# A change to a kernel

A Trainium2 kernel in Tile. Each change is traced through the code before it is run; then its result is given, and at the end why.

## The inputs

The reference program's inputs, by name, type and shape:

~~~text
x: float32 [32, 128, 2048]
cond_128: float32 [32, 128]
fside_S_0: float32 [128]
L0_cond_W0: float32 [128, 128]
L0_cond_b0: float32 [128]
L0_cond_W1: float32 [128, 128]
L0_cond_b1: float32 [128]
L0_cond_W2: float32 [128, 8]
L0_cond_b2: float32 [8]
L0_cond_weight: float32 [8, 128, 128, 1]
L0_cond_bias_k: float32 [8, 128]
L0_ffn_W: float32 [2048, 2048]
L0_ffn_bias: float32 [2048]
L0_ffn_A: float32 [16, 16, 2048]
L0_ffn_Bf: float32 [16, 2048, 16]
L0_ffn_coeffs: float32 [16]
L0_ffn_scales: float32 [16]
L1_cond_weight: float32 [128, 32, 9]
L1_cond_c_weight: float32 [128, 128]
L1_ffn_up: float32 [16, 128, 512]
L1_ffn_down: float32 [16, 512, 128]
L1_ffn_perm: int32 [2048]
~~~

## The kernel

This version passes the check below.

~~~python
from contextlib import ExitStack
import concourse.bass as bass
import concourse.tile as tile
from concourse import mybir
from concourse.masks import make_identity
from concourse._compat import with_exitstack
FP = mybir.dt.float32
I32 = mybir.dt.int32
AF = mybir.ActivationFunctionType
ALU = mybir.AluOpType
AX = mybir.AxisListType
PSUM = bass.MemoryType.PSUM
DRAM = bass.MemoryType.DRAM
P = 128
B = 32
L = 2048
QW = 512
KEXP = 8
GR = 4
GC = 32
TAPS = 9
NPH = 4
NK = 4
NM = QW // NK
NQ = QW // 2
NCH = L // P
NH = 16
MC = 4
GB = 4
NG = B // GB
GT = GB * P
SLOTS = 24
SMALLS = (
    ("cond", B), ("W0", P), ("b0", 1), ("W1", P), ("b1", 1), ("W2", KEXP), ("b2", KEXP),
    ("bias_k", KEXP), ("cw", GR * P), ("fside", GR),
)
ROUNDS = ("P1", "P2", "P6", "P7", "P5", "P3", "P4")
THIRD = ("P2", "P6", "P7", "P5", "P3")
SKIP = ()
@with_exitstack
def adaln_ffn_kernel(
    ctx: ExitStack,
    tc: tile.TileContext,
    x: bass.AP,
    xT: bass.AP,
    smalls: bass.AP,
    mixT: bass.AP,
    WT: bass.AP,
    fbias: bass.AP,
    A: bass.AP,
    BfT: bass.AP,
    coeffs: bass.AP,
    toep: bass.AP,
    ffw: bass.AP,
    perm: bass.AP,
    out: bass.AP,
):
    nc = tc.nc
    dram = ctx.enter_context(tc.tile_pool(name="dram", bufs=1, space=DRAM))
    const = ctx.enter_context(tc.tile_pool(name="const", bufs=1))
    agp = ctx.enter_context(tc.tile_pool(name="agp", bufs=2))
    big = ctx.enter_context(tc.tile_pool(name="big", bufs=SLOTS))
    psum = ctx.enter_context(tc.tile_pool(name="psum", bufs=1, space=PSUM))
    banks = [psum.tile([P, QW], FP, name=f"bank{i}", tag=f"bank{i}") for i in range(8)]
    def slot(name, shape=(P, L)):
        return big.tile(list(shape), FP, name=name, tag="s")
    def bank():
        return banks.pop(0)
    def done(*ps):
        banks.extend(ps)
    def halves(t):
        return [t[:, r * NQ : (r + 1) * NQ] for r in range(2)]
    def scratch(name, shape=(P, L)):
        return dram.tile(list(shape), FP, name=name, tag=name)
    hx_d = [scratch(f"hx_d{g}", (L, 2, GT)) for g in range(NG)]
    wb_d = {
        (kh, oh, kc): scratch(f"wb_d{kh}{oh}{kc}")
        for kh in range(2) for oh in range(2) for kc in range(4)
    }
    t2_d = {kc: scratch(f"t2_d{kc}") for kc in range(4)}
    t3_d = {kc: scratch(f"t3_d{kc}") for kc in range(4)}
    w1_d = scratch("w1_d", (1, L))
    red_d = scratch("red_d", (P, L // GC))
    tw_d = scratch("tw_d")
    te_d = scratch("te_d", (P, KEXP * P))
    ag_d = [scratch(f"ag_d{i}") for i in range(B // NCH)]
    part_d = {
        (n, g): scratch(f"{n}_d{g}")
        for n in ("s1", "s2", "s3", "p1", "u1", "u2", "u3", "c00", "c01", "c10", "c11")
        for g in range(NG)
    }
    ident = const.tile([B, B], FP, name="ident", tag="ident")
    make_identity(nc, ident)
    mix = const.tile([P, KEXP, P], FP, name="mix", tag="mix")
    att_bc = const.tile([P, B * KEXP], FP, name="att_bc", tag="att_bc")
    aggb = const.tile([P, B], FP, name="aggb", tag="aggb")
    ctxb = const.tile([P, GR, B], FP, name="ctxb", tag="ctxb")
    ctx34 = const.tile([P, GR, B], FP, name="ctx34", tag="ctx34")
    pos = const.tile([P, NH], I32, name="pos", tag="pos")
    row = const.tile([P, NH], I32, name="row", tag="row")
    orow = const.tile([P, NG, NH], I32, name="orow", tag="orow")
    wsc = const.tile([P, 2], FP, name="wsc", tag="wsc")
    cs = const.tile([P, 4], FP, name="cs", tag="cs")
    a_sb = [slot(f"a_sb{h}", (P, 2, 2, 4, P)) for h in range(2)]
    bf_sb = [slot(f"bf_sb{h}", (P, 2, 2, QW)) for h in range(2)]
    def a_load(h, k0, k1):
        for ki in range(2):
            i0 = (2 * h + ki) * QW
            nc.sync.dma_start(
                a_sb[h][:, :, ki, k0:k1].rearrange("p c k i -> p c (k i)"),
                A[:, :, i0 + k0 * P : i0 + k1 * P],
            )
    def a_scale(h, k0, k1):
        for c in range(2):
            cols = a_sb[h][:, c, :, k0:k1]
            nc.vector.tensor_scalar(cols, cols, wsc[:, c : c + 1], None, ALU.mult)
    def b_load(h, q, o0=0, n=QW):
        i0 = (2 * h + q) * QW + o0
        nc.sync.dma_start(bf_sb[h][:, :, q, o0 : o0 + n], BfT[:, :, i0 : i0 + n])
    def warm_up():
        t = slot("warm", (P, QW))
        nc.vector.memset(t, 0.0)
        pw = bank()
        for _ in range(2):
            nc.tensor.matmul(pw, lhsT=t[:, 0:P], rhs=t, start=True, stop=True)
        done(pw)
    wsum = slot("wsum", (P, 2, 2, QW))
    def w_load(kh, oh, kc):
        t = slot(f"w_{kh}{oh}{kc}", (P, 2, 2, QW))
        nc.sync.dma_start(t.rearrange("p k o c -> p (k o c)"), WT[kh, oh, kc])
        return t
    def w_store(k, t):
        nc.gpsimd.dma_start(wb_d[k], t.rearrange("p k o c -> p (k o c)"))
    def w_make(k, t, between=lambda: None):
        kh, oh, kc = k
        for oi in range(2):
            for ki in range(2):
                pw = bank()
                n = QW // 2 if k == (0, 0, 0) and oi == 0 else QW
                for o0 in range(0, QW, n):
                    for c in range(2):
                        nc.tensor.matmul(
                            pw[:, o0 : o0 + n], lhsT=a_sb[kh][:, c, ki, kc],
                            rhs=bf_sb[oh][:, c, oi, o0 : o0 + n], start=(c == 0), stop=(c == 1),
                        )
                nc.vector.tensor_tensor(t[:, ki, oi], pw, t[:, ki, oi], ALU.add)
                done(pw)
                between()
        w_store(k, t)
    def a_combine(kh, tt):
        s = slot(f"sa_{kh}", (P, 4, 4, P))
        x11, x12, x21, x22 = (a_sb[kh][:, c, ki] for ki in range(2) for c in range(2))
        tt(s[:, 0], x21, x22, ALU.add)
        tt(s[:, 1], s[:, 0], x11, ALU.subtract)
        tt(s[:, 2], x11, x21, ALU.subtract)
        tt(s[:, 3], x12, s[:, 1], ALU.subtract)
        return {
            "P1": x11, "P2": x12, "P3": s[:, 3], "P4": x22,
            "P5": s[:, 0], "P6": s[:, 1], "P7": s[:, 2],
        }
    def b_combine(oh, tt):
        t = slot(f"tb_{oh}", (P, 4, QW))
        b11, b12, b21, b22 = (bf_sb[oh][:, c, oi] for c in range(2) for oi in range(2))
        parts = [
            (t[:, 0], b12, b11), (t[:, 1], b22, t[:, 0]), (t[:, 2], b22, b12), (t[:, 3], b21, t[:, 1])
        ]
        def part():
            if parts:
                tt(*parts.pop(0), ALU.subtract)
        return part, {
            "P1": b11, "P2": b21, "P3": b22, "P4": t[:, 3],
            "P5": t[:, 0], "P6": t[:, 1], "P7": t[:, 2],
        }
    def w_make_two(ks, ts, sa, tb):
        pxs, pys, pzs = ([bank() for _ in ks] for _ in range(3))
        def product(n, ps, first, last, ki, oi):
            for (_, _, kc), p, t in zip(ks, ps, ts):
                nc.tensor.matmul(
                    p, lhsT=sa[n][:, kc], rhs=tb[n], start=first, stop=last, skip_group_check=True
                )
                nc.vector.tensor_tensor(t[:, ki, oi], p, t[:, ki, oi], ALU.add)
        product("P1", pxs, True, False, 0, 0)
        product("P2", pzs, True, True, 0, 0)
        done(*pzs)
        product("P6", pxs, False, False, 0, 1)
        product("P5", pys, True, False, 1, 1)
        product("P7", pxs, False, False, 1, 1)
        product("P3", pys, False, True, 0, 1)
        done(*pys)
        product("P4", pxs, False, True, 1, 0)
        done(*pxs)
        for k, t in zip(ks, ts):
            w_store(k, t)
    def row_sums(oh, t):
        for ki in range(2):
            nc.vector.tensor_tensor(wsum[:, oh], wsum[:, oh], t[:, ki], ALU.add)
    def inner_weights(name, ts, between=lambda kc: None):
        t1, t2, t4 = (slot(f"{name}_t{k}", (P, 4, QW)) for k in (1, 2, 4))
        tt = nc.gpsimd.tensor_tensor
        for kc, t in enumerate(ts):
            between(kc)
            b11, b12, b21, b22 = (t[:, ki, oi] for ki in range(2) for oi in range(2))
            tt(t1[:, kc], b12, b11, ALU.subtract)
            tt(t2[:, kc], b22, t1[:, kc], ALU.subtract)
            tt(t4[:, kc], b21, t2[:, kc], ALU.subtract)
        for t in ts:
            tt(t[:, 0, 1], t[:, 1, 1], t[:, 0, 1], ALU.subtract)
        return {
            "t4": t4,
            "P1": [t[:, 0, 0] for t in ts], "P2": [t[:, 1, 0] for t in ts],
            "P3": [t[:, 1, 1] for t in ts], "P7": [t[:, 0, 1] for t in ts],
            "P4": [t4[:, kc] for kc in range(4)], "P5": [t1[:, kc] for kc in range(4)],
            "P6": [t2[:, kc] for kc in range(4)],
        }
    def x_load(g, tp, kh):
        t = slot(f"xt_{g}{tp}{kh}", (P, 2, 2, QW))
        nc.sync.dma_start(t.rearrange("p k s c -> p (k s c)"), xT[g, tp, kh])
        return t
    def part_load(n, g, shape=(P, 2, 2, QW)):
        t = slot(f"{n}_{g}", shape)
        nc.sync.dma_start(t.rearrange("p k s c -> p (k s c)"), part_d[n, g])
        return t
    def part_store(n, g, t, eng=nc.gpsimd):
        eng.dma_start(part_d[n, g], t.rearrange("p k s c -> p (k s c)"))
    def pieces(out, a, b, op):
        for i in range(2):
            for j in range(2):
                nc.gpsimd.tensor_tensor(out[:, i, j], a[:, i, j], b[:, i, j], op)
    def x_loads(r, g):
        return {
            "P1": lambda: [x_load(g, 0, 0)],
            "P2": lambda: [x_load(g, 0, 1)],
            "P6": lambda: [x_load(g, 1, 0), x_load(g, 1, 1), x_load(g, 0, 0)],
            "P7": lambda: [part_load("s3", g)] if g > 1 else [x_load(g, 0, 0), x_load(g, 1, 0)],
            "P5": lambda: [part_load("s1", g)],
            "P4": lambda: [x_load(g, 1, 1)],
            "P3": lambda: [x_load(g, 0, 1), part_load("s2", g)],
        }[r]()
    def x_combine(r, g, ts):
        a = ts[0]
        tt = nc.gpsimd.tensor_tensor
        if r == "P6":
            b, c, a = ts
            pieces(b, b, c, ALU.add)
            part_store("s1", g, b, nc.scalar)
            pieces(a, b, a, ALU.subtract)
            part_store("s2", g, a, nc.scalar)
        elif len(ts) > 1:
            pieces(a, a, ts[1], ALU.subtract)
        xa[steps.index((r, g))] = a
        s = slot(f"s_{r}{g}", (P, 4, QW))
        a11, a12, a21, a22 = a[:, 0, 0], a[:, 1, 0], a[:, 0, 1], a[:, 1, 1]
        tt(s[:, 0], a21, a22, ALU.add)
        tt(s[:, 1], s[:, 0], a11, ALU.subtract)
        tt(s[:, 2], a11, a21, ALU.subtract)
        tt(s[:, 3], a12, s[:, 1], ALU.subtract)
        return {
            "P1": a11, "P2": a12, "P3": s[:, 3], "P4": a22,
            "P5": s[:, 0], "P6": s[:, 1], "P7": s[:, 2],
        }
    xa = {}
    ADDED = {
        "P1": [(None, "p1")],
        "P2": [("p1", "c00")],
        "P6": [("p1", "u1")],
        "P7": [("u1", "u2")],
        "P5": [("u1", "u3"), ("u2", "c11")],
        "P4": [("u2", "c10")],
        "P3": [("u3", "c01")],
    }
    def multiply(r, g, lhs, rhs, olds, between):
        px, py, pz = bank(), bank(), bank()
        accs = olds if olds[0] is not None else [slot(f"m_{r}{g}", (P, 2, 2, QW))]
        fresh = set()
        def add(si, oi, ps):
            for acc in accs:
                to = acc[:, si, oi]
                if olds[0] is not None or (si, oi) in fresh:
                    nc.vector.tensor_tensor(to, ps, to, ALU.add)
                else:
                    nc.scalar.copy(to, ps)
            fresh.add((si, oi))
        def product(k, ps, first, last):
            for kc in range(4):
                nc.tensor.matmul(
                    ps, lhsT=lhs[k][:, bass.ts(kc, P)], rhs=rhs[k][kc],
                    start=first and kc == 0, stop=last and kc == 3, skip_group_check=True,
                )
        product("P1", px, True, False)
        add(0, 0, px)
        between(0)
        product("P2", pz, True, True)
        add(0, 0, pz)
        done(pz)
        between(1)
        product("P6", px, False, False)
        add(0, 1, px)
        between(2)
        product("P5", py, True, False)
        add(1, 1, py)
        between(3)
        product("P7", px, False, False)
        add(1, 1, px)
        between(4)
        product("P3", py, False, True)
        add(0, 1, py)
        done(py)
        between(5)
        product("P4", px, False, True)
        add(1, 0, px)
        done(px)
        for (_, new), acc in zip(ADDED[r], accs):
            part_store(new, g, acc, nc.sync)
    def third_weights(name, rhs):
        ops, quarters = [], []
        for i, k in enumerate(("P2", "P4")):
            t = slot(f"{name}_q{i}", (P, 4, 2, NQ))
            q = {"P1": [], "P2": [], "P3": [], "P4": [], "P5": [], "P6": [], "P7": []}
            for kc in range(2):
                (r11, r12), (r21, r22) = (halves(rhs[k][2 * h + kc]) for h in range(2))
                for n, r in zip(q, (r11, r21, r22, t[:, 3, kc], t[:, 0, kc], t[:, 1, kc], t[:, 2, kc])):
                    q[n].append(r)
                if i == 0:
                    tt = nc.gpsimd.tensor_tensor
                    tt(t[:, 0, kc], r12, r11, ALU.subtract)
                    tt(t[:, 1, kc], r22, t[:, 0, kc], ALU.subtract)
                    tt(t[:, 2, kc], r22, r12, ALU.subtract)
                    tt(t[:, 3, kc], r21, t[:, 1, kc], ALU.subtract)
            quarters.append(q)
        (r11, r12), (r21, r22) = (
            [rhs["t4"][:, 2 * h : 2 * h + 2, n * NQ : (n + 1) * NQ] for n in range(2)]
            for h in range(2)
        )
        ops = [
            (t[:, 0], r12, r11), (t[:, 1], r22, t[:, 0]), (t[:, 2], r22, r12), (t[:, 3], r21, t[:, 1])
        ]
        return quarters, ops
    def in_pair(r, g):
        return r in THIRD and (r, g // 2) not in SKIP
    def third_inputs(i, eng):
        (x11, x12), (x21, x22) = (
            [xa[n][:, 1, :, h * NQ : (h + 1) * NQ] for h in range(2)] for n in (i, i + 1)
        )
        tt = eng.tensor_tensor
        t = slot(f"sq_{i}", (P, 4, 2, NQ))
        tt(t[:, 0], x21, x22, ALU.add)
        tt(t[:, 1], t[:, 0], x11, ALU.subtract)
        tt(t[:, 2], x11, x21, ALU.subtract)
        tt(t[:, 3], x12, t[:, 1], ALU.subtract)
        return {
            "P1": x11, "P2": x12, "P3": t[:, 3], "P4": x22,
            "P5": t[:, 0], "P6": t[:, 1], "P7": t[:, 2],
        }
    def multiply_third(r, g, lhs, rhs, olds, between, quarters, sq):
        px, py = bank(), bank()
        if sq:
            qx, qy, qz = bank(), bank(), bank()
            both = [held.pop(), olds]
        def add(si, oi, ps):
            for acc in olds:
                nc.vector.tensor_tensor(acc[:, si, oi], ps, acc[:, si, oi], ALU.add)
        def product(k, ps, first, last):
            for kc in range(4):
                nc.tensor.matmul(
                    ps, lhsT=lhs[k][:, bass.ts(kc, P)], rhs=rhs[k][kc],
                    start=first and kc == 0, stop=last and kc == 3, skip_group_check=True,
                )
        def quarter(k, ps, first, last, *to):
            if not sq:
                return
            for i, out in enumerate(halves(ps)):
                for kc in range(2):
                    nc.tensor.matmul(
                        out, lhsT=sq[k][:, i, bass.ts(kc, P)], rhs=quarters[i][k][kc],
                        start=first and i == 0 and kc == 0, stop=last and i == 1 and kc == 1,
                        skip_group_check=True,
                    )
            for b, h in to:
                for acc in both[b]:
                    part = acc[:, :, 0, h * NQ : (h + 1) * NQ]
                    nc.vector.tensor_tensor(
                        part, ps.rearrange("p (s n) -> p s n", s=2), part, ALU.add
                    )
        product("P1", px, True, False)
        add(0, 0, px)
        between(0)
        quarter("P1", qx if sq else None, True, False, (0, 0))
        quarter("P2", qz if sq else None, True, True, (0, 0))
        if sq:
            done(qz)
        product("P5", py, True, False)
        add(1, 1, py)
        between(1)
        quarter("P6", qx if sq else None, False, False, (0, 1))
        quarter("P5", qy if sq else None, True, False, (1, 1))
        product("P6", px, False, False)
        add(0, 1, px)
        between(2)
        quarter("P7", qx if sq else None, False, False, (1, 1))
        quarter("P3", qy if sq else None, False, True, (0, 1))
        if sq:
            done(qy)
        product("P3", py, False, True)
        add(0, 1, py)
        done(py)
        between(3)
        quarter("P4", qx if sq else None, False, True, (1, 0))
        if sq:
            done(qx)
        product("P7", px, False, True)
        add(1, 1, px)
        add(1, 0, px)
        done(px)
        between(4)
        between(5)
        if not sq:
            held.append(olds)
            return
        for b, accs in enumerate(both):
            for (_, new), acc in zip(ADDED[r], accs):
                part_store(new, g - 1 + b, acc, nc.sync)
    held = []
    def outer_weights(r, kc):
        def get(d):
            t = slot(f"wo_{r}{kc}", (P, 2, 2, QW))
            nc.sync.dma_start(t.rearrange("p k o c -> p (k o c)"), d)
            return t
        def w(kh, oh):
            return wb_d[kh, oh, kc]
        srcs = {
            "P6": [w(1, 1), w(0, 1), w(0, 0)],
            "P7": [t3_d[kc]],
            "P5": [w(0, 1), w(0, 0)],
            "P4": [w(1, 0), t2_d[kc]],
            "P3": [w(1, 1)],
        }[r]
        ts = [get(d) for d in srcs]
        def combine():
            def keep(d, t):
                nc.scalar.dma_start(d[kc], t.rearrange("p k o c -> p (k o c)"))
            if len(ts) > 1:
                pieces(ts[0], ts[0], ts[1], ALU.subtract)
            if len(ts) > 2:
                keep(t3_d, ts[0])
                pieces(ts[2], ts[0], ts[2], ALU.add)
                keep(t2_d, ts[2])
            return ts[-1 if len(ts) > 2 else 0]
        return combine
    ags = {}
    late, ins, pms, xgs, x1ts, va, vb, hts, open_ = {}, {}, {}, {}, {}, {}, {}, {}, {}
    def mixed_kernel(b, ks):
        if ks[0] == 0:
            ags[b] = agp.tile([P, P], FP, name=f"ags_{b}", tag="ag")
        ag = ags[b]
        for k in ks:
            att = att_bc[:, b * KEXP + k : b * KEXP + k + 1]
            if k == 0:
                nc.vector.tensor_scalar(ag, mix[:, 0], att, None, ALU.mult)
            else:
                nc.vector.scalar_tensor_tensor(ag, mix[:, k], att, ag, ALU.mult, ALU.add)
        if ks[-1] == KEXP - 1:
            nc.scalar.dma_start(ag_d[b // NCH][:, bass.ts(b % NCH, P)], ags.pop(b))
    def mix_loads(b):
        g, tp, s = b // GB, b % GB // 2, b % 2
        ag = agp.tile([P, P], FP, name=f"agl_{b}", tag="ag")
        nc.sync.dma_start(ag, ag_d[b // NCH][:, bass.ts(b % NCH, P)])
        u = slot(f"u_{b}", (P, NPH, QW))
        for oh in range(2):
            nc.sync.dma_start(
                u[:, 2 * oh : 2 * oh + 2].rearrange("p o c -> p (o c)"),
                part_d[f"c{tp}{oh}", g][:, s * 1024 : (s + 1) * 1024],
            )
        xt = slot(f"x_{b}", (P, NPH, QW))
        nc.sync.dma_start(xt.rearrange("p f n -> p (f n)"), x[b])
        ins[b] = u, xt, ag
    def mix_bias(b):
        xt = ins[b][1]
        for f in range(NPH):
            nc.gpsimd.tensor_tensor(xt[:, f], xt[:, f], late["fb"][:, f], ALU.add)
    def mix_begin(b):
        pms[b] = [bank() for f in range(NPH)]
        for f, pm in enumerate(pms[b]):
            nc.scalar.mul(pm, late["w1"][:, f], aggb[:, b : b + 1])
    def mix_work(b):
        u, xt, ag = ins.pop(b)
        c, j = divmod(b, 2)
        if j == 0:
            xgs[c] = [slot(f"xg_{c}_{i}", (P, 2, 2, QW)) for i in range(2)]
        for f, pm in enumerate(pms.pop(b)):
            nc.tensor.matmul(
                pm, lhsT=ag, rhs=u[:, f], start=False, stop=True, skip_group_check=True
            )
            nc.vector.tensor_tensor(xt[:, f], pm, xt[:, f], ALU.add)
            done(pm)
            for i in range(2):
                nc.sync.dma_start(
                    xgs[c][i][f * GC : (f + 1) * GC, :, j], xt[i * 2 * GC : (i + 1) * 2 * GC, f]
                )
    def store(c, o, h, t):
        g, j = c // 2, c % 2
        nc.sync.dma_start(
            hx_d[g][:, o, j * 2 * P : (j + 1) * 2 * P].rearrange(
                "(p h s) t -> p h s t", h=2, s=2 * NM // GC
            )[:, h],
            t.rearrange("p k s j r c -> p (k s) (j r c)"),
        )
    def rows_tile(name):
        return slot(name, (P, 2, NM // GC, 2, GR, GC))
    def rows(t, k, i, v):
        for r in range(2):
            nc.vector.transpose(
                t[:, k, :, :, 2 * i + r].rearrange("p s j c -> p j s c"),
                v[:, r].rearrange("p j (s c) -> p j s c", c=GC),
            )
    def residual_rows(c, j, h):
        if j == 0:
            x1ts[c, h] = rows_tile(f"x1t_{c}{h}")
        t = x1ts[c, h]
        for k in range(2):
            for i in range(2):
                n0 = (2 * h + k) * NM
                nc.vector.transpose(
                    t[:, k, :, j, 2 * i : 2 * i + 2].rearrange("p s r c -> p r s c"),
                    xgs[c][i][:, :, j, n0 : n0 + NM].rearrange("p r (s c) -> p r s c", c=GC),
                )
        if j == 1:
            store(c, 1, h, x1ts.pop((c, h)))
    def conv_inputs(c, i, part):
        xg = xgs[c][i].rearrange("p r j n -> p (r j) n")
        d = [xg[:, :, k * NM : (k + 1) * NM] for k in range(NK)]
        tt, stt = nc.vector.tensor_tensor, nc.vector.scalar_tensor_tensor
        low, high = xg[:, :, 0 : 2 * NM], xg[:, :, 2 * NM : 4 * NM]
        if i == 0 and part == 0:
            vb[c] = slot(f"vb_{c}", (P, 2, 2, 4 * NM))
        if part < 2:
            if part == 0:
                va[c, i] = slot(f"va_{c}{i}", (P, 4, 4 * NM))
            v = [va[c, i][:, q].rearrange("p (r m) -> p r m", r=4) for q in range(4)]
            oes = [
                vb[c][:, h].rearrange("p q (r m) -> p (q r m)", r=4).rearrange(
                    "p (r k m) -> p r (k m)", r=4, k=2
                )
                for h in (1 - i, i)
            ]
            (o0, e0), (o1, e1) = ((t[:, :, 0:NM], t[:, :, NM : 2 * NM]) for t in oes)
            if part == 0:
                stt(oes[0], low, -4.0, high, ALU.mult, ALU.add)
                tt(v[0], e0, o0, ALU.add)
                tt(oes[1], high, low, ALU.subtract)
                stt(v[2], o1, 2.0, e1, ALU.mult, ALU.add)
            else:
                tt(v[1], e0, o0, ALU.subtract)
                stt(v[3], o1, -2.0, e1, ALU.mult, ALU.add)
        else:
            v0, v5 = (vb[c][:, i, q].rearrange("p (r m) -> p r m", r=4) for q in range(2))
            stt(v0, d[1], -5.0, d[3], ALU.mult, ALU.add)
            stt(v5, d[2], -1.25, d[0], ALU.mult, ALU.add)
            w0, w5 = v0[:, :, 1:NM], v5[:, :, 0 : NM - 1]
            stt(w0, d[3][:, :, 0 : NM - 1], 4.0, w0, ALU.mult, ALU.add)
            stt(w5, d[0][:, :, 1:NM], 0.25, w5, ALU.mult, ALU.add)
    def conv_product(ps, k, i, v, first, last):
        for r, (out, rhs) in enumerate(zip(halves(ps), halves(v))):
            w = late["tw"][:, k - 1] if 1 <= k <= 4 else late["te"][:, k // 5]
            nc.tensor.matmul(
                out, lhsT=w[:, 2 * i + r], rhs=rhs,
                start=first and r == 0, stop=last and r == 1, skip_group_check=True,
            )
    def biased(out, ps, c, i, bias, scale):
        for r in range(2):
            for j in range(2):
                part = slice((2 * r + j) * NM, (2 * r + j + 1) * NM)
                b = 2 * c + j
                nc.scalar.activation(
                    out[:, part], ps[:, part], AF.Identity,
                    bias=bias[:, 2 * i + r, b : b + 1], scale=scale,
                )
    def conv_tile(c, i, name):
        return agp.tile([P, QW], FP, name=f"{name}_{c}{i}", tag=name, bufs=1)
    def conv_begin(c, i):
        px, py = bank(), bank()
        v = va[c, i]
        conv_product(px, 1, i, v[:, 0], True, False)
        conv_product(py, 3, i, v[:, 2], True, False)
        q, s = conv_tile(c, i, "cq"), conv_tile(c, i, "cs")
        biased(q, px, c, i, ctxb, 2.0)
        nc.scalar.mul(s, py, 2.0)
        open_[c, i] = px, py, q, s
    def conv_middle(c, i):
        px, py, q, s = open_[c, i]
        v = va[c, i]
        conv_product(px, 2, i, v[:, 1], False, False)
        conv_product(py, 4, i, v[:, 3], False, True)
        r = conv_tile(c, i, "cr")
        biased(r, py, c, i, ctxb, 2.0)
        nc.vector.tensor_tensor(q, q, px, ALU.subtract)
        nc.vector.tensor_tensor(s, s, py, ALU.subtract)
        nc.vector.tensor_tensor(v[:, 2], px, r, ALU.add)
        done(py)
        open_[c, i] = px, q, s, r
    def conv_end(c, i):
        px, q, s, r = open_.pop((c, i))
        y = va[c, i]
        pd = bank()
        conv_product(pd, 5, i, vb[c][:, i, 1], True, True)
        conv_product(px, 0, i, vb[c][:, i, 0], False, True)
        stt = nc.vector.scalar_tensor_tensor
        nc.vector.tensor_tensor(y[:, 1], q, s, ALU.add)
        stt(q, s, 4.0, q, ALU.mult, ALU.add)
        nc.vector.tensor_tensor(y[:, 3], pd, q, ALU.add)
        biased(y[:, 0], px, c, i, ctx34, 1.0)
        done(pd, px)
        stt(y[:, 0], r, 0.25, y[:, 0], ALU.mult, ALU.add)
    def conv_rows(c, i):
        if i == 0:
            hts[c] = [rows_tile(f"ht_{c}{h}") for h in range(2)]
        y = va.pop((c, i))
        for k in (1, 2, 3, 0):
            rows(hts[c][k // 2], k % 2, i, y[:, k].rearrange("p (r j m) -> p r j m", r=2, j=2))
        if i == 1:
            for h, t in enumerate(hts.pop(c)):
                store(c, 0, h, t)
    def stage(k, f):
        for c in range(B // 2):
            n = k - (8 * c - 21)
            if -2 <= n <= 9:
                f(c, n)
    def stage_first(c, n):
        if n in (-2, 1):
            mix_loads(2 * c + (n == 1))
        if n in (-1, 2):
            mix_bias(2 * c + (n == 2))
    def stage_second(c, n):
        if n in (6, 9):
            conv_middle(c, int(n == 9))
        if n in (5, 8):
            conv_inputs(c, int(n == 8), 1)
        if n in (0, 2):
            mix_begin(2 * c + n // 2)
    def stage_third(k):
        stage(k, third_products)
        stage(k, third_rest)
    def third_products(c, n):
        if n in (5, 8):
            conv_begin(c, int(n == 8))
        if n in (6, 9):
            conv_end(c, int(n == 9))
        if n in (0, 2):
            mix_work(2 * c + n // 2)
    def third_rest(c, n):
        if n in (6, 9):
            conv_rows(c, int(n == 9))
        if n == 3:
            residual_rows(c, 0, 0)
            residual_rows(c, 0, 1)
        if n in (4, 5, 7, 8):
            conv_inputs(c, int(n > 5), 2 * (n in (5, 8)))
        if n in (4, 5):
            residual_rows(c, 1, n - 4)
        if n == 8:
            xgs.pop(c)
    ws = []
    t_ring, gl_ring = [], []
    def rings():
        for i in range(3):
            t = slot(f"t_{i}", (P, 2, 2, GT))
            t_ring.extend(t[:, j] for j in range(2))
        for i in range(2):
            t = slot(f"gl_{i}", (P, MC, GT))
            gl_ring.extend(t[:, m] for m in range(MC))
    def gather(g, h, t):
        nc.gpsimd.indirect_dma_start(
            out=t.rearrange("p k t -> p (k t)"), out_offset=None,
            in_=hx_d[g].rearrange("l k t -> l (k t)"),
            in_offset=bass.IndirectOffsetOnAxis(ap=row[:, h : h + 1], axis=0),
        )
    def gather_two(k):
        for i in range(2):
            ts[k + i] = t_ring.pop(0)
            gather(*heads[k + i], ts[k + i])
    def ffn_up(g, h, t):
        gl = [gl_ring.pop(0) for m in range(MC)]
        w = ws[h // 2][:, h % 2]
        for m in range(MC):
            pu = bank()
            nc.tensor.matmul(
                pu, lhsT=w[:, m * P : (m + 1) * P], rhs=t[:, 0], start=True, stop=True
            )
            nc.scalar.activation(gl[m], pu, AF.Gelu)
            done(pu)
        return gl
    def ffn_down(g, h, gl, t):
        pd = bank()
        w = ws[h // 2][:, h % 2]
        for m in range(MC):
            nc.tensor.matmul(
                pd, lhsT=w[:, (MC + m) * P : (MC + m + 1) * P], rhs=gl[m],
                start=(m == 0), stop=(m == MC - 1),
            )
        gl_ring.extend(gl)
        nc.vector.tensor_tensor(t[:, 1], pd, t[:, 1], ALU.add)
        done(pd)
        nc.gpsimd.indirect_dma_start(
            out=out, out_offset=bass.IndirectOffsetOnAxis(ap=orow[:, g, h : h + 1], axis=0),
            in_=t[:, 1], in_offset=None,
        )
        t_ring.append(t)
    def pair(k):
        t = slot(f"ws{k}", (P, 2, 8 * P))
        nc.sync.dma_start(t.rearrange("p h w -> p (h w)"), ffw[k])
        ws.append(t)
    def late_loads():
        late["tw"] = slot("tw_l", (P, 4, GR, P))
        nc.sync.dma_start(late["tw"].rearrange("p k r c -> p (k r c)"), tw_d)
        late["w1"] = slot("w1", (P, NPH, QW))
        nc.sync.dma_start(late["w1"].rearrange("p f n -> p (f n)"), w1_d.to_broadcast([P, L]))
        late["fb"] = slot("fb", (P, NPH, QW))
        nc.sync.dma_start(
            late["fb"].rearrange("p f n -> p (f n)"), fbias.to_broadcast([P, L])
        )
    def small():
        sm = slot("small")
        used = [0]
        def take(rows, cols):
            used[0] += cols
            return sm[0:rows, used[0] - cols : used[0]]
        cond_s, w0, b0s, w1, b1s, w2, b2s, bk, cw, fb = (take(P, n) for _, n in SMALLS)
        nc.scalar.dma_start(sm[:, 0 : used[0]], smalls)
        nc.scalar.dma_start(pos, perm)
        nc.scalar.dma_start(mix, mixT)
        h0, h1 = take(P, B), take(P, B)
        lg, ex, att = (take(B, KEXP) for _ in range(3))
        mx, su, rs = (take(B, 1) for _ in range(3))
        adiag = take(B, B * KEXP)
        ones = take(P, P)
        nc.gpsimd.memset(ones, 1.0)
        yield
        p0 = bank()
        nc.tensor.matmul(p0[:, :B], lhsT=w0, rhs=cond_s, start=True, stop=True)
        nc.scalar.activation(h0, p0[:, :B], AF.Gelu, bias=b0s)
        done(p0)
        yield
        p1 = bank()
        nc.tensor.matmul(p1[:, :B], lhsT=w1, rhs=h0, start=True, stop=True)
        nc.scalar.activation(h1, p1[:, :B], AF.Gelu, bias=b1s)
        done(p1)
        yield
        p2 = bank()
        nc.tensor.matmul(p2[:B, :KEXP], lhsT=h1, rhs=w2, start=True, stop=True)
        nc.vector.tensor_tensor(lg, p2[:B, :KEXP], b2s[0:B], ALU.add)
        done(p2)
        nc.vector.tensor_reduce(mx, lg, AX.X, ALU.max)
        nc.vector.tensor_scalar(lg, lg, mx, None, ALU.subtract)
        nc.scalar.activation(ex, lg, AF.Exp)
        nc.vector.tensor_reduce(su, ex, AX.X, ALU.add)
        nc.vector.reciprocal(rs, su)
        nc.vector.tensor_scalar(att, ex, rs, None, ALU.mult)
        nc.vector.tensor_tensor(
            adiag.rearrange("b (c k) -> b c k", k=KEXP),
            ident.unsqueeze(2).to_broadcast([B, B, KEXP]),
            att.unsqueeze(1).to_broadcast([B, B, KEXP]),
            ALU.mult,
        )
        yield
        p3 = bank()
        nc.tensor.matmul(p3[:, : B * KEXP], lhsT=ones[0:B], rhs=adiag, start=True, stop=True)
        nc.vector.tensor_copy(att_bc, p3[:, : B * KEXP])
        done(p3)
        ab = att_bc.rearrange("p (b k) -> p b k", k=KEXP)
        nc.vector.tensor_scalar(aggb, ab[:, :, 0], bk[:, 0:1], None, ALU.mult)
        for k in range(1, KEXP):
            nc.vector.scalar_tensor_tensor(
                aggb, ab[:, :, k], bk[:, k : k + 1], aggb, ALU.mult, ALU.add
            )
        for r in range(GR):
            p4 = bank()
            nc.tensor.matmul(
                p4[:, :B], lhsT=cw[:, r * P : (r + 1) * P], rhs=cond_s, start=True, stop=True
            )
            nc.vector.tensor_scalar(ctxb[:, r], p4[:, :B], fb[:, r : r + 1], None, ALU.add)
            done(p4)
        nc.vector.tensor_scalar(ctx34, ctxb, 0.75, None, ALU.mult)
        nc.vector.tensor_scalar(row, pos, 3, 9, ALU.bitwise_and, ALU.logical_shift_left)
        nc.vector.tensor_scalar(
            orow[:, 0], pos, 0x1FC, None, ALU.bitwise_and
        )
        nc.vector.tensor_scalar(orow[:, 1], pos, 9, None, ALU.logical_shift_right)
        nc.vector.tensor_tensor(row, row, orow[:, 0], ALU.add)
        nc.vector.tensor_tensor(row, row, orow[:, 1], ALU.add)
        for g in range(NG):
            nc.vector.tensor_scalar(orow[:, g], pos, g * L, None, ALU.add)
        yield
        while len(made) < 16:
            yield
        wsq = slot("wsq", (P, NPH, 16, GC))
        red, four = take(P, 4 * 16), take(GC, 4 * 4 * 16)
        col, line = take(GC, 4 * 16), take(GC, 4 * 16)
        for o in range(NPH):
            nc.vector.transpose(wsq[:, o].rearrange("p j c -> p (j c)"), wsum[:, o // 2, o % 2])
            nc.vector.tensor_reduce(red[:, o * 16 : (o + 1) * 16], wsq[:, o], AX.X, ALU.add)
        yield
        nc.scalar.dma_start(red_d, red)
        yield
        nc.scalar.dma_start(
            four.rearrange("c (g j) -> c g j", g=4), red_d.rearrange("(g c) j -> c g j", g=4)
        )
        yield
        nc.vector.tensor_reduce(col, four.rearrange("c (g j) -> c j g", g=4), AX.X, ALU.add)
        nc.vector.transpose(line, col)
        yield
        nc.scalar.dma_start(
            w1_d.rearrange("u (h j c) -> (u j) h c", h=2, c=GC),
            line.rearrange("j (h c) -> j h c", c=GC),
        )
        yield
        tw, t1 = slot("tw", (P, 4, GR, P)), slot("t1", (P, 4, GR, P))
        nc.sync.dma_start(t1[:, 0:3], toep)
        yield
        yield
        T0, T1, T2 = (t1[:, i] for i in range(3))
        stt = nc.vector.scalar_tensor_tensor
        nc.vector.tensor_tensor(tw[:, 1], T0, T2, ALU.add)
        nc.scalar.mul(tw[:, 1], tw[:, 1], -1 / 6)
        yield
        stt(tw[:, 0], T1, -1 / 6, tw[:, 1], ALU.mult, ALU.add)
        stt(tw[:, 1], T1, 1 / 6, tw[:, 1], ALU.mult, ALU.add)
        yield
        stt(tw[:, 3], T2, 4.0, T0, ALU.mult, ALU.add)
        nc.scalar.mul(tw[:, 3], tw[:, 3], 1 / 12)
        yield
        stt(tw[:, 2], T1, 1 / 6, tw[:, 3], ALU.mult, ALU.add)
        stt(tw[:, 3], T1, -1 / 6, tw[:, 3], ALU.mult, ALU.add)
        nc.sync.dma_start(tw_d, tw.rearrange("p k r c -> p (k r c)"))
        yield
        nc.scalar.mul(T0, T0, 0.25)
        nc.scalar.mul(T1, T2, 4.0)
        nc.sync.dma_start(te_d, t1[:, 0:2].rearrange("p k r c -> p (k r c)"))
        yield
    ctx.enter_context(tc.manual_schedule())
    made = []
    blocks = [
        (kh, oh, kc) for kh, oh in ((0, 0), (0, 1), (1, 1), (1, 0)) for kc in range(4)
    ]
    steps = [(r, g) for r in ROUNDS for g in range(NG)]
    warm_up()
    nc.sync.dma_start(cs, coeffs)
    nc.vector.tensor_tensor(wsc, cs[:, 0:2], cs[:, 2:4], ALU.mult)
    a_load(0, 0, 1)
    a_scale(0, 0, 1)
    b_load(0, 0, 0, QW // 2)
    b_load(0, 0, QW // 2, QW // 2)
    b_load(0, 1)
    a_load(0, 1, 4)
    a_scale(0, 1, 4)
    wt = {k: w_load(*k) for k in blocks[0:2]}
    xs = {0: [x_load(0, 0, 0)]}
    for k in blocks[2:4]:
        wt[k] = w_load(*k)
    for q in range(2):
        b_load(1, q)
    for k in blocks[4:6]:
        wt[k] = w_load(*k)
    nc.gpsimd.memset(wsum, 0.0)
    lhs, sa, tb = {}, {}, {}
    sa[0] = a_combine(0, nc.gpsimd.tensor_tensor)
    first = [wt.pop(k) for k in blocks[0:4]]
    part, tb[1] = b_combine(1, nc.vector.tensor_tensor)
    def make_first(kc):
        t = first[kc]
        if kc == 3:
            w_make(blocks[kc], t, part)
        else:
            w_make(blocks[kc], t)
        made.append(blocks[kc])
        if kc == 2:
            lhs[0] = x_combine(*steps[0], xs.pop(0))
        nc.gpsimd.tensor_tensor(wsum[:, 0, 1], wsum[:, 0, 1], t[:, 0, 1], ALU.add)
    rhs = inner_weights("P1", first, make_first)
    a_load(1, 0, 4)
    unsummed, unsummed_first = [], list(first)
    olds = {}
    chain = small()
    nxt, waiting, ts = {}, {}, {}
    heads = [(g, h) for g in range(NG) for h in range(NH)]
    def olds_load(i):
        r, g = steps[i]
        olds[i] = [old and part_load(old, g) for old, _ in ADDED[r]]
    for i, (r, g) in enumerate(steps):
        ri = i // NG
        last_round = ri + 1 == len(ROUNDS)
        if i + 1 < len(steps):
            if i + 1 not in xs:
                xs[i + 1] = x_loads(*steps[i + 1])
            if not last_round:
                lhs[i + 1] = x_combine(*steps[i + 1], xs.pop(i + 1))
                if r in THIRD and g == 0:
                    quarters, quarter_ops = third_weights(r, rhs)
                if in_pair(r, g) and g % 2 == 0 and g > 0 and r != "P6":
                    sq = third_inputs(i, nc.gpsimd)
        if i == 0:
            olds_load(0)
        if i + 1 < len(steps) and not last_round:
            olds_load(i + 1)
        ahead = i + 2 < len(steps) and ri > 0 and not last_round
        if ahead and steps[i + 2][0] != "P6":
            xs[i + 2] = x_loads(*steps[i + 2])
        if g == NG - (1 if ri else 2) and ri < len(ROUNDS) - 1:
            nxt = inner_weights(ROUNDS[ri + 1], [nxt[kc] for kc in range(4)])
        if ri == 0:
            ks = blocks[4 + 2 * g : 6 + 2 * g]
            if ks:
                two = [wt.pop(k) for k in ks]
                w_make_two(ks, two, sa[ks[0][0]], tb[ks[0][1]])
                made.extend(ks)
                if g == 1:
                    a_scale(1, 0, 4)
                    sa[1] = a_combine(1, nc.gpsimd.tensor_tensor)
                if g == 3:
                    part, tb[0] = b_combine(0, nc.gpsimd.tensor_tensor)
                    for _ in range(4):
                        part()
                for k, t in zip(ks, two):
                    unsummed.append((k[1], t))
                    if k[:2] == (1, 0):
                        nxt[k[2]] = t
        elif ri + 1 < len(ROUNDS):
            for k, combine in waiting.items():
                nxt[k] = combine()
            waiting = {}
            if 2 <= g < 6:
                waiting[g - 2] = outer_weights(ROUNDS[ri + 1], g - 2)
        if last_round and g == 0:
            late_loads()
        if last_round and g == 2:
            late["te"] = mix.rearrange("p (k r) c -> p k r c", k=2)
            nc.sync.dma_start(mix.rearrange("p k c -> p (k c)"), te_d)
        k0 = 3 * (g - NG)
        if last_round:
            stage(k0, stage_first)
        def between(j):
            b = (ri - 1) * (NG - 2) + g + 1 if ri > 0 else g - (NG - 2)
            if (g in range(1, NG - 1) if ri > 0 else g >= NG - 2) and b < B and j < KEXP // 2:
                mixed_kernel(b, (2 * j, 2 * j + 1))
            if ri == 0 and j == 2:
                for k in blocks[6 + 2 * g : 8 + 2 * g]:
                    wt[k] = w_load(*k)
            if r in THIRD and j < 4 and quarter_ops:
                nc.vector.tensor_tensor(*quarter_ops.pop(0), ALU.subtract)
            if j == 3 and ahead and steps[i + 2][0] == "P6":
                xs[i + 2] = x_loads(*steps[i + 2])
            if ri == 0 and j in (1, 3) and unsummed:
                row_sums(*unsummed.pop())
            if ri == 0 and j == 5 and unsummed_first:
                t = unsummed_first.pop(0)
                tt = nc.vector.tensor_tensor
                tt(wsum[:, 0, 0], wsum[:, 0, 0], t[:, 0, 0], ALU.add)
                tt(wsum[:, 0], wsum[:, 0], t[:, 1], ALU.add)
            if last_round:
                if j == 3 and i + 1 < len(steps):
                    lhs[i + 1] = x_combine(*steps[i + 1], xs.pop(i + 1))
                    olds_load(i + 1)
                if j in (2, 4):
                    stage(k0 + j // 2, stage_first)
                if j % 2:
                    stage_third(k0 + j // 2)
                else:
                    stage(k0 + j // 2, stage_second)
        if ri == 0 and g > 1:
            other = x_load(g, 1, 0)
        if in_pair(r, g):
            multiply_third(
                r, g, lhs.pop(i), rhs, olds.pop(i), between, quarters, sq if g % 2 else None
            )
        else:
            multiply(r, g, lhs.pop(i), rhs, olds.pop(i), between)
        if ri == 0 and g > 1:
            pieces(other, xa[i], other, ALU.subtract)
            part_store("s3", g, other)
        xa.pop(i - 1, None)
        if in_pair(r, g) and g % 2 == 0 and (g == 0 or r == "P6"):
            sq = third_inputs(i, nc.vector)
        next(chain, None)
        if i > 5:
            next(chain, None)
        if last_round and g >= 6:
            pair(g - 6)
        if last_round and g == 7:
            rings()
            gather_two(0)
        if g == NG - 1 and ri + 1 < len(ROUNDS):
            rhs = nxt
            nxt = {}
    before = None
    for k, (g, h) in enumerate(heads):
        if k % 2 == 0 and k + 2 < len(heads):
            gather_two(k + 2)
        stage(k, stage_first)
        if k % 2 == 0 and k // 2 + 2 < NH // 2:
            pair(k // 2 + 2)
        t = ts.pop(k)
        gl = ffn_up(g, h, t)
        stage(k, stage_second)
        if before is not None:
            ffn_down(*before)
        stage_third(k)
        before = (g, h, gl, t)
    ffn_down(*before)
def kernel(**inputs):
    import numpy as np
    import concourse.bacc as bacc
    from concourse.bass_utils import run_bass_kernel_spmd
    a = {k: np.asarray(v) for k, v in inputs.items()}
    order = np.arange(L).reshape(NM, NK, NPH).transpose(2, 1, 0).ravel()
    chan = np.arange(P).reshape(2, 2, GC).transpose(0, 2, 1).ravel()
    cw = a["L1_cond_weight"].reshape(GR, GC, GC, TAPS)
    toep = np.zeros((NPH, GC, 3, GR, NPH, GC), cw.dtype)
    for i in range(NPH):
        for j in range(NPH):
            for s in range(3):
                k = NPH * (s - 1) + i - j + TAPS // 2
                if 0 <= k < TAPS:
                    toep[i, :, s, :, j, :] = cw[:, :, :, k].transpose(2, 0, 1)
    WT = a["L0_ffn_W"].T[:, order].reshape(2, 2, 4, P, 2, 2, QW)
    xT = a["x"].reshape(NG, 2, 2, P, 2, 2, 4, P)
    down = a["L1_ffn_down"].reshape(NH, MC, P, P).transpose(0, 2, 1, 3).reshape(NH, P, MC * P)
    ffw = np.concatenate([a["L1_ffn_up"], down], axis=2)
    cw1 = a["L1_cond_c_weight"].T.reshape(P, GR, 1, GC)
    smalls = {
        "cond": a["cond_128"].T,
        "W0": a["L0_cond_W0"],
        "b0": a["L0_cond_b0"],
        "W1": a["L0_cond_W1"],
        "b1": a["L0_cond_b1"],
        "W2": a["L0_cond_W2"],
        "b2": np.tile(a["L0_cond_b2"], (P, 1)),
        "bias_k": a["L0_cond_bias_k"].T[chan],
        "cw": np.tile(cw1, (1, 1, NPH, 1)),
        "fside": np.tile(a["fside_S_0"].reshape(GR, GC).T, (NPH, 1)),
    }
    laid = {
        "x": a["x"][:, chan][:, :, order],
        "xT": xT.transpose(0, 1, 4, 7, 5, 2, 6, 3).reshape(NG, 2, 2, P, L),
        "smalls": np.concatenate([smalls[n].reshape(P, w) for n, w in SMALLS], axis=1),
        "mixT": a["L0_cond_weight"][..., 0].transpose(2, 0, 1)[:, :, chan],
        "WT": WT.transpose(0, 4, 2, 3, 1, 5, 6).reshape(2, 2, 4, P, L),
        "fbias": a["L0_ffn_bias"].reshape(1, L)[:, order],
        "A": a["L0_ffn_A"].reshape(2, P, L).transpose(1, 0, 2),
        "BfT": a["L0_ffn_Bf"].transpose(0, 2, 1).reshape(2, P, L).transpose(1, 0, 2)[:, :, order],
        "coeffs": np.concatenate(
            [np.repeat(a[f"L0_ffn_{n}"], 16).reshape(2, P).T for n in ("coeffs", "scales")], axis=1
        ),
        "toep": toep.reshape(P, 3, GR, P),
        "ffw": ffw.reshape(NH // 2, 2, P, 8 * P).transpose(0, 2, 1, 3).reshape(NH // 2, P, L),
        "perm": a["L1_ffn_perm"].reshape(NH, P).T,
    }
    nc = bacc.Bacc("TRN2", target_bir_lowering=False, num_devices=1)
    arrays, args = {}, []
    for name, v in laid.items():
        v = np.ascontiguousarray(v)
        arrays[f"in_{name}"] = v
        args.append(
            nc.dram_tensor(f"in_{name}", v.shape, mybir.dt.from_np(v.dtype), kind="ExternalInput").ap()
        )
    args.append(nc.dram_tensor("out_0", (NG * L, GT), FP, kind="ExternalOutput").ap())
    with tile.TileContext(nc) as tc:
        adaln_ffn_kernel(tc, *args)
    r = run_bass_kernel_spmd(nc, [arrays], core_ids=[0])
    o = r.results[0]["out_0"].reshape(NG, L, GB, P)
    return np.ascontiguousarray(o.transpose(0, 2, 3, 1)).reshape(B, P, L)
~~~

## The check

Each version is built for the chip and then run in the instruction-level simulator with its race detector on. The run must end, and the outputs must be finite and agree with the reference within bounds. A version can fail by a data race, a semaphore race, a deadlock, NaN or inf, wrong values, a read of memory that it has not written, or a refusal by the build. The simulator fills memory that was never written with NaN and refuses most reads of bytes that still belong to an earlier tile. Tile gives a tile its slot at its first write; tiles of one tag take their slots in the order in which the code first writes them, while other ready work may be reordered; a deadlock over slots is found when the kernel is built. The race detector takes semaphore waits and drains, with what follows from them, as order. Queue order serves between TensorE's matmuls and transposes, except in the row-tile case below; on another engine it does not order a compute instruction's write after an earlier compute instruction's read, whatever the distance. It also counts as data races, when nothing orders them, two engines on one PSUM bank and 32-partition quadrant, reads included; two matmuls from different row tiles of one tiling mode into one bank and quadrant; and two Pool instructions in which different Q7 cores both read or both write the same 16 partitions, the cores being counted from each operand's start partition. A wait on an engine's compute instruction covers its earlier compute instructions. Most reads of SBUF or PSUM bytes last written under another tensor's name are refused, padding included.

## Change 1, to the kernel above

~~~diff
--- before.py
+++ after.py
@@ -86,7 +86,7 @@
     ag_d = [scratch(f"ag_d{i}") for i in range(B // NCH)]
     part_d = {
         (n, g): scratch(f"{n}_d{g}")
-        for n in ("s1", "s2", "s3", "p1", "u1", "u2", "u3", "c00", "c01", "c10", "c11")
+        for n in ("s1", "s2", "s3", "c00", "c01", "c10", "c11")
         for g in range(NG)
     }
     ident = const.tile([B, B], FP, name="ident", tag="ident")
@@ -259,27 +259,39 @@
             "P5": s[:, 0], "P6": s[:, 1], "P7": s[:, 2],
         }
     xa = {}
-    ADDED = {
-        "P1": [(None, "p1")],
-        "P2": [("p1", "c00")],
-        "P6": [("p1", "u1")],
-        "P7": [("u1", "u2")],
-        "P5": [("u1", "u3"), ("u2", "c11")],
-        "P4": [("u2", "c10")],
-        "P3": [("u3", "c01")],
+    SUMS = {
+        "P1": (None, ("c00", "c01"), None),
+        "P2": (None, ("c00",), ALU.add),
+        "P6": (None, ("c01",), ALU.add),
+        "P7": ("c01", ("c11", "c10"), None),
+        "P5": (None, ("c01", "c11"), ALU.add),
+        "P3": (None, ("c01",), ALU.add),
+        "P4": (None, ("c10",), ALU.add),
     }
-    def multiply(r, g, lhs, rhs, olds, between):
+    def sum_store(r, g, acc):
+        for n in SUMS[r][1]:
+            if SUMS[r][2]:
+                nc.gpsimd.dma_start(
+                    part_d[n, g], acc.rearrange("p k s c -> p (k s c)"), accum_op=SUMS[r][2]
+                )
+            else:
+                part_store(n, g, acc, nc.sync)
+    def put(acc, fresh, si, oi, ps):
+        to = acc[:, si, oi]
+        if (si, oi) in fresh:
+            nc.vector.tensor_tensor(to, ps, to, ALU.add)
+        else:
+            nc.scalar.copy(to, ps)
+            fresh.update([(si, oi), (si, oi, 0), (si, oi, 1)])
+    def begin(r, g, old):
+        if old is not None:
+            return old, {(si, oi, *h) for si in range(2) for oi in range(2) for h in ((), (0,), (1,))}
+        return slot(f"m_{r}{g}", (P, 2, 2, QW)), set()
+    def multiply(r, g, lhs, rhs, acc, between):
         px, py, pz = bank(), bank(), bank()
-        accs = olds if olds[0] is not None else [slot(f"m_{r}{g}", (P, 2, 2, QW))]
-        fresh = set()
+        acc, fresh = acc
         def add(si, oi, ps):
-            for acc in accs:
-                to = acc[:, si, oi]
-                if olds[0] is not None or (si, oi) in fresh:
-                    nc.vector.tensor_tensor(to, ps, to, ALU.add)
-                else:
-                    nc.scalar.copy(to, ps)
-            fresh.add((si, oi))
+            put(acc, fresh, si, oi, ps)
         def product(k, ps, first, last):
             for kc in range(4):
                 nc.tensor.matmul(
@@ -309,8 +321,7 @@
         product("P4", px, False, True)
         add(1, 0, px)
         done(px)
-        for (_, new), acc in zip(ADDED[r], accs):
-            part_store(new, g, acc, nc.sync)
+        stores.append((r, g, acc))
     def third_weights(name, rhs):
         ops, quarters = [], []
         for i, k in enumerate(("P2", "P4")):
@@ -351,14 +362,14 @@
             "P1": x11, "P2": x12, "P3": t[:, 3], "P4": x22,
             "P5": t[:, 0], "P6": t[:, 1], "P7": t[:, 2],
         }
-    def multiply_third(r, g, lhs, rhs, olds, between, quarters, sq):
+    def multiply_third(r, g, lhs, rhs, acc, between, quarters, sq):
         px, py = bank(), bank()
+        acc, fresh = acc
         if sq:
             qx, qy, qz = bank(), bank(), bank()
-            both = [held.pop(), olds]
+            both = [held.pop(), (acc, fresh)]
         def add(si, oi, ps):
-            for acc in olds:
-                nc.vector.tensor_tensor(acc[:, si, oi], ps, acc[:, si, oi], ALU.add)
+            put(acc, fresh, si, oi, ps)
         def product(k, ps, first, last):
             for kc in range(4):
                 nc.tensor.matmul(
@@ -376,11 +387,22 @@
                         skip_group_check=True,
                     )
             for b, h in to:
-                for acc in both[b]:
-                    part = acc[:, :, 0, h * NQ : (h + 1) * NQ]
+                acc, fresh = both[b]
+                part = acc[:, :, 0, h * NQ : (h + 1) * NQ]
+                new = [si for si in range(2) if (si, 0, h) not in fresh]
+                if not new:
                     nc.vector.tensor_tensor(
                         part, ps.rearrange("p (s n) -> p s n", s=2), part, ALU.add
                     )
+                    continue
+                for si, p in enumerate(halves(ps)):
+                    if si in new:
+                        nc.scalar.copy(part[:, si], p)
+                        fresh.add((si, 0, h))
+                    else:
+                        nc.vector.tensor_tensor(part[:, si], p, part[:, si], ALU.add)
+                if {(1, 0, 0), (1, 0, 1)} <= fresh:
+                    fresh.add((1, 0))
         product("P1", px, True, False)
         add(0, 0, px)
         between(0)
@@ -414,12 +436,11 @@
         between(4)
         between(5)
         if not sq:
-            held.append(olds)
+            held.append((acc, fresh))
             return
-        for b, accs in enumerate(both):
-            for (_, new), acc in zip(ADDED[r], accs):
-                part_store(new, g - 1 + b, acc, nc.sync)
-    held = []
+        for b, (acc, _) in enumerate(both):
+            stores.append((r, g - 1 + b, acc))
+    held, stores = [], []
     def outer_weights(r, kc):
         def get(d):
             t = slot(f"wo_{r}{kc}", (P, 2, 2, QW))
@@ -877,16 +898,21 @@
     rhs = inner_weights("P1", first, make_first)
     a_load(1, 0, 4)
     unsummed, unsummed_first = [], list(first)
-    olds = {}
+    olds, sums = {}, {}
     chain = small()
     nxt, waiting, ts = {}, {}, {}
     heads = [(g, h) for g in range(NG) for h in range(NH)]
     def olds_load(i):
         r, g = steps[i]
-        olds[i] = [old and part_load(old, g) for old, _ in ADDED[r]]
+        olds[i] = SUMS[r][0] and part_load(SUMS[r][0], g)
+    def sum_begin(i):
+        sums[i] = begin(*steps[i], olds.pop(i))
     for i, (r, g) in enumerate(steps):
         ri = i // NG
         last_round = ri + 1 == len(ROUNDS)
+        if i == 0:
+            olds_load(0)
+        sum_begin(i)
         if i + 1 < len(steps):
             if i + 1 not in xs:
                 xs[i + 1] = x_loads(*steps[i + 1])
@@ -896,8 +922,6 @@
                     quarters, quarter_ops = third_weights(r, rhs)
                 if in_pair(r, g) and g % 2 == 0 and g > 0 and r != "P6":
                     sq = third_inputs(i, nc.gpsimd)
-        if i == 0:
-            olds_load(0)
         if i + 1 < len(steps) and not last_round:
             olds_load(i + 1)
         ahead = i + 2 < len(steps) and ri > 0 and not last_round
@@ -968,16 +992,19 @@
             other = x_load(g, 1, 0)
         if in_pair(r, g):
             multiply_third(
-                r, g, lhs.pop(i), rhs, olds.pop(i), between, quarters, sq if g % 2 else None
+                r, g, lhs.pop(i), rhs, sums.pop(i), between, quarters, sq if g % 2 else None
             )
         else:
-            multiply(r, g, lhs.pop(i), rhs, olds.pop(i), between)
+            multiply(r, g, lhs.pop(i), rhs, sums.pop(i), between)
         if ri == 0 and g > 1:
             pieces(other, xa[i], other, ALU.subtract)
             part_store("s3", g, other)
         xa.pop(i - 1, None)
         if in_pair(r, g) and g % 2 == 0 and (g == 0 or r == "P6"):
             sq = third_inputs(i, nc.vector)
+        for what in stores:
+            sum_store(*what)
+        stores.clear()
         next(chain, None)
         if i > 5:
             next(chain, None)
~~~

### Trace

1. The hunks in order.
- `part_d` loses the DRAM tiles `p1`, `u1`, `u2`, `u3`.
- `ADDED` becomes `SUMS`; `sum_store` adds accumulating DMAs on `nc.gpsimd` into `c00`, `c01`, `c11`, `c10`; `put` picks copy or add by the set `fresh`; `begin` makes tile `m_{r}{g}` (tag `s`) or reuses a loaded one; `multiply` takes one `(acc, fresh)`.
- `multiply` appends to `stores` in place of storing.
- `multiply_third` takes `(acc, fresh)`; `both` holds pairs; its `add` calls `put(acc, fresh, ...)`.
- `quarter` gains `acc, fresh = both[b]` and ScalarE copies out of halves of `qx` and `qy`.
- `held` holds pairs; `stores` gets both tiles of a pair.
- `olds_load` loads only for P7; `sum_begin` is new, called at the top of each step.
- `sums.pop(i)` is passed on; `sum_store` runs at the end of each step.

2. Do the outer sums keep their values? With mK the product of round K, the old chain gave c00 = m1+m2, u1 = m1+m6, u2 = u1+m7, c11 = u2+m5, u3 = u1+m5, c01 = u3+m3, c10 = u2+m4. New, in `ROUNDS` order: P1 writes m1 to c00 and c01; P2 adds m2 to c00; P6 makes c01 = m1+m6; P7 loads c01, adds m7, writes c11 and c10; P5 adds m5 to c01 and c11; P3 adds m3 to c01; P4 adds m4 to c10. All four agree with the old totals.

3. Names and scope. In `quarter`, `acc, fresh = both[b]` binds names local to `quarter`. They are assigned before use there, and the `add` closure still sees the outer `acc` of group g. In the closing loop `for b, (acc, _) in enumerate(both)` the outer name is rebound only after the last `add`. For i = 0, `SUMS["P1"][0] and ...` is None, so `begin` makes `m_P10`. Later steps get `olds[i+1]` from `olds_load(i + 1)`, in the last round from `between(3)`; step 48 (P4, g=0) gets it at step 47, where `last_round` is false. No key is missing.

4. `multiply` (P1, P4) with an empty `fresh`: (0,0) copy from px, (0,0) add from pz, (0,1) copy, (1,1) copy from py, (1,1) add, (0,1) add, (1,0) copy. Every quarter of `acc` is copied before it is read. ScalarE and VectorE take turns on one bank tile, and Tile serialises two engines on the same bank within a tensor.

5. `multiply_third`, even g, P2 g=0: `sq` is None, so the quarters return at once. (0,0) copy, (1,1) copy, (0,1) copy, (0,1) add, `add(1, 1, px)` adds, `add(1, 0, px)` copies. The held `fresh` then has all four (si, oi) with both halves.

6. Odd g, P2 g=1, new `m_P21`, `fresh` empty. `add(0, 0, px)` copies and records (0,0), (0,0,0), (0,0,1). The quarters with `to` = (0,0), (0,0), (0,1) have b=0, the held tile: `new` is empty and the old add runs. `quarter("P5", qy, ..., (1, 1))` has b=1, h=1: (0,0,1) is present, (1,0,1) is not, `new = [1]`. si=0: VectorE adds `qy[:, 0:256]` into `acc[:, 0, 0, 256:512]`, written by the first copy. si=1: ScalarE copies `qy[:, 256:512]` to `acc[:, 1, 0, 256:512]`. The two read one bank from two engines; the Trainium skill, "PSUM — Partial Sum Buffer", counts read against read in one bank and quadrant as a collision, and Tile's bank tracking on tile `qy` orders them. `quarter("P7", ..., (1, 1))` finds `new` empty and adds. `quarter("P4", qx, ..., (1, 0))`: h=0, `new = [1]`, add for si=0, copy to `acc[:, 1, 0, 0:256]`; both halves are now recorded, so (1,0) joins `fresh`. The last `add(1, 0, px)` therefore adds rather than overwrites. `halves(ps)` splits as `"p (s n) -> p s n"` with s=2 does. g=7 runs the same way. In P7 `begin` marks all twelve keys, so only adds occur.

7. Is the accumulating DMA legal and ordered? The Trainium skill, "DMA: Bandwidth & Descriptors", allows accumulation only from GpSimd and warns that another write landing between its read and write is lost. It is issued on `nc.gpsimd`, fp32 to fp32, SBUF [128, 2048] to DRAM [128, 2048], each element named once. Each destination was first written under its own name: c00 and c01 at P1, c11 and c10 at P7. Accesses to `c01_d0`: write after step 0, accumulate after step 17, load at step 23, accumulate after 33 and 41, load in `mix_loads`. All are accesses of one pool tile, between which Tile draws dependencies. The P7 load for g=7 is issued at step 30; P6 stored g=7 after step 23. The builder's signature for `accum_op` is not printed, nor how the simulator splits 8 KiB rows for accumulation.

8. Does deferring the store put it behind a reader? In the last round k0 = 3(g−8), and `mix_loads(2c)` runs at k = 8c−23, `mix_loads(2c+1)` at 8c−20. c=0: k=−23, which is `stage(k0 + 1, stage_first)` at j=2 of g=0, inside `multiply`. It loads b=0: group 0, tp=0, so c00 and c01, complete since step 41. b=1 at k=−20 also has tp=0. c=1: b=2 at k=−15, g=3, reads c10 and c11 of group 0; c10 was accumulated after g=0. c=3: b=6 at k=1, in the head loop, after all stores. The order holds with steps to spare.

9. Slots of tag `s` (24). Each accumulator lives until its DMA at the end of the step, slightly longer than before. In odd steps `third_inputs(i, nc.vector)` does not run, so the pair's stores follow `multiply_third` directly. In round P1 the store now follows `pieces(other, ...)` in code; `other` was loaded before `multiply`, so nothing new is first written in between. Against that, prefetched `olds` tiles go away in P2, P6, P5, P3, P4 (two per step in P5), and `m_` takes its slot only at its first copy. Peak use falls or stays. Can a Pool instruction ahead of the store block on a slot the store frees? The next step's `x_combine` comes after `sum_store` in code. With `ri == 0`, `m_P1g` is held across `pieces` and `part_store("s3")`, neither of which needs a new slot. No cycle is found.

10. Neighbours. The new ScalarE copies sit among `nc.scalar` stores of s1, s2 and, in P4, `mix_begin` and `biased`; these wait on work issued earlier in code. On Pool the new DMA follows `pieces` or `x_combine` work and reads a tile written by ScalarE and VectorE, a cross-engine dependency. PSUM reads are fp32 with one PSUM input each. `bank()` and `done()` counts are unchanged.

11. Weighing. The sums match, every byte of each new accumulator is copied before it is added to, and no reader precedes its store. The riskiest on-chip access is `add(1, 0, px)` in odd steps, closed by `fresh.add((1, 0))`. The riskiest DRAM access is the accumulate into c01 and c11, covered by the plain stores of P1 and P7. What remains possible is a refusal of the 1 MiB accumulating DMA by the build, then a slot deadlock. The forecast is a pass.

Verdict before the run: it passes the check (chance of passing: 76 in 100).

### Result

The version deadlocked.

~~~text
DeadlockException: Deadlock detected!
Tile m_P67_2265 (needed by I-2304, InstTensorCopy from kernel.py::284) is waiting for a slot of tag 's' of pool 'big' (bufs=24); all of that tag's slots are held by P6_q0_1728, P6_q1_1737, P6_t2_1623, P6_t4_1624, P7_t1_2281, P7_t2_2282, P7_t4_2283, c01_0_2275, m_P66_2204, s_P67_2215, s_P70_2270, sq_22_2260, wo_P60_1234, wo_P61_1299, wo_P62_1406, wo_P63_1466, wo_P70_1892, wo_P71_1957, wo_P72_2056, wo_P73_2121, xt_000_2220, xt_100_2277, xt_110_2279, xt_700_2188.
If the tiles on a line above must be live at the same time, raise bufs= for their tag or give some of them another tag.
  line 1091, in kernel: with tile.TileContext(nc) as tc:
~~~

## Trying a fix

`m_P67`, the sum of step 23, waits for a slot at its first write, `nc.scalar.copy(to, ps)` in `put`, while 24 tiles hold tag `s`. Earlier in code, that step first writes `c01_0`, `xt_100`, `xt_110` and `P7_t1`, `P7_t2`, `P7_t4`. The last takes the slot that `P6_t1` gives up. Without its copy, product P6 cannot follow in `px`, so `P6_t2` and the later operands stay held. Before the change, `olds_load(23)` loaded `p1` during step 22 and so took the slot first; `None` in `SUMS` set the fault off. A repair must claim the slot at that place, in every round without a load except P1. A small DMA on `nc.sync` keeps the old queue; a Vector or Pool write could block releases.

~~~diff
--- before.py
+++ after.py
@@ -287,5 +287,8 @@
         if old is not None:
             return old, {(si, oi, *h) for si in range(2) for oi in range(2) for h in ((), (0,), (1,))}
-        return slot(f"m_{r}{g}", (P, 2, 2, QW)), set()
+        t = slot(f"m_{r}{g}", (P, 2, 2, QW))
+        if r != "P1":
+            nc.sync.dma_start(t[:, 0, 0, 0:4], coeffs)
+        return t, set()
     def multiply(r, g, lhs, rhs, acc, between):
         px, py, pz = bank(), bank(), bank()
@@ -899,5 +902,5 @@
     a_load(1, 0, 4)
     unsummed, unsummed_first = [], list(first)
-    olds, sums = {}, {}
+    sums = {}
     chain = small()
     nxt, waiting, ts = {}, {}, {}
@@ -905,7 +908,5 @@
     def olds_load(i):
         r, g = steps[i]
-        olds[i] = SUMS[r][0] and part_load(SUMS[r][0], g)
-    def sum_begin(i):
-        sums[i] = begin(*steps[i], olds.pop(i))
+        sums[i] = begin(r, g, SUMS[r][0] and part_load(SUMS[r][0], g))
     for i, (r, g) in enumerate(steps):
         ri = i // NG
@@ -913,5 +914,4 @@
         if i == 0:
             olds_load(0)
-        sum_begin(i)
         if i + 1 < len(steps):
             if i + 1 not in xs:
~~~

Each sum now takes its slot where the old load did, on the same queue; P5 claims one tile instead of two. In step 23 `P7_t4` then waits for `P6_t2`, which the products release. The four touched columns are overwritten by the first ScalarE copy, behind the DMA. Risks are the accumulating stores on Pool, which release tiles later than the old `nc.sync` stores, and the untested `accum_op` path. A pass is more likely than not. Chance of passing: 77 in 100.

The patched version passed the check.

The run confirms the whole patch and shows the accumulating DMAs built and run; it was not run on a chip. That `P7_t4` then waits for `P6_t2` is a count from the code, not shown. The list of what step 23 first writes ahead of `m_P67` leaves out `s_P70`. The message shows the wait of step 23 alone; that a repair must claim the slot exactly where the old load did, and in the other rounds too, is not shown. The patch cures the deadlock and adds 40 small loads, on which the first copies wait. It gives up the late slot claim. The dropped full loads stay dropped, and no other place needs mending.

## Why change 1 failed

The deciding rule is Tile's: tiles of one tag are first written in code order, and the slot comes with that write, not with the `slot` call in `begin`. Declaring the sum at the top of the step therefore reserved nothing.

The kernel before the change had as many accumulators in step 23. What protected it was order: the prefetched load stood ahead of `inner_weights`, so the tile left waiting was one for which the multiply itself frees slots.

On a chip. The build stops while the instructions are being ordered, so no program exists and nothing reaches a chip.

The trace in hindsight. Step 9 went wrong in "No cycle is found." That "`m_` takes its slot only at its first copy" is true, but the step took the late first write as a saving, though an unchanged demand can still deadlock when its order changes. It also listed no step with `g == NG - (1 if ri else 2)`, where `inner_weights` adds three tiles while four old and four new weight tiles are live, in step 23 all of them `wo_` tiles.

The clause "prefetched `olds` tiles go away in P2, P6, P5, P3, P4" is true of those rounds' own loads but saves no slot in step 23: `olds_load(i + 1)` loads for P7 there, and the pair's two `m_` tiles replace its two loaded ones. The cycle test looked at Pool stores, not at `px`. Its sentence "The next step's `x_combine` comes after `sum_store` in code" is false: `x_combine(*steps[i + 1], xs.pop(i + 1))` runs in step i, ahead of that step's `sum_store`, and so does `inner_weights`, whose Pool writes take slots.

Step 11 ranked a refusal of the accumulating DMA first; the patched version keeps that DMA and passes. The step numbers in steps 7 and 8 recount correctly.

To carry over. When a change moves a tile's first write later within a shared pool tag, such as from a prefetched load to a copy out of PSUM, list the tag's live tiles in code order at the fullest step, here the last trip of a round. Check that the tile on which progress depends still gets a slot after everything written ahead of it.
